# A change to a kernel

A Trainium2 kernel in raw Bass. Each change is traced through the code before it is run; then its result is given, and at the end why.

## The inputs

From the reference program:

~~~python
kernel_name = 'mk_seq_postln_d1_jaxref_r8_d7ed37'
~~~

The reference program's inputs, by name, type and shape:

~~~text
L0_attn_x: float32 [4, 1024, 128]
L0_attn_W_in: float32 [128, 416]
L0_attn_conv_k: float32 [4, 1, 160]
L0_attn_theta: float32 [1, 1, 32, 4, 8]
L0_attn_decay_slopes: float32 [28]
L0_attn_anchor_slopes: float32 [4]
L0_attn_score_scale: float32 [32]
L0_attn_W_re: float32 [4, 4]
L0_attn_W_im: float32 [4, 4]
L0_attn_norm_scale: float32 [8]
L0_attn_W_out: float32 [128, 128]
L0_ffn_router_w: float32 [8, 128]
L0_ffn_w_fc: float32 [8, 512, 128]
L0_ffn_w_proj: float32 [8, 128, 512]
L0_ffn_shared_fc: float32 [512, 128]
L0_ffn_shared_proj: float32 [128, 512]
~~~

## The kernel

This version passes the check below. Parts that the changes do not touch are left out, as marked.

~~~python
from contextlib import ExitStack
import concourse.bass as bass
from concourse import mybir
ALU = mybir.AluOpType
ACT = mybir.ActivationFunctionType
AX = mybir.AxisListType
F32 = mybir.dt.float32
F32R = mybir.dt.float32r
I32 = mybir.dt.int32
U32 = mybir.dt.uint32
P = 128
D = 128
B, L = 4, 1024
TPB = L // P
NT = B * TPB
K, H, M, KQ = 32, 4, 8, 4
REP = K // KQ
KH = K * H
HM = H * M
NF = KH * M
TAPS = 4
HALO = TAPS - 1
E, FF = 8, 512
FC = FF // P
NE = E + 1
GT = 4
BLANK = 4
KG = 64
GK = KH // KG
U = 4
NG = NT // GT
NTOK = B * L
SG = NG // 2
NCONST = 22 + GK * M + KG + TAPS * KH
ROWS = 256
TILES = (2 * NTOK + E * (ROWS - 1)) // ROWS
REGION = NTOK
TABLE = E * REGION + E * ROWS
RW = D + 2
NOWHERE = 1 << 20
ROUND = 12582912.0
TURN = 6.283185
HALF_PI = 1.5707963267948966
EPS = 1e-5
def build(nc, x, x_T, w_mem, w_query, consts, dist, tabs, W_out, router_T, w_up, w_down, out):
    ctx = ExitStack()
    def sb(name, shape, dt=F32):
        return ctx.enter_context(nc.sbuf_tensor(name, shape, dt))
    with ctx:
        x_tok = sb("x_tok", [P, NT, D])
        y_all = sb("y_all", [P, NT, KH])
        ident = sb("ident", [P, P])
        tri = sb("tri", [P, P])
        w_out = sb("w_out", [P, D])
        routerT = sb("routerT", [P, E])
        rows = sb("rows", [P, P + NT])
        table = nc.dram_tensor("table_scratch", (TABLE, RW), F32, kind="Internal").ap()
        pick_dram = nc.dram_tensor("pick_scratch", (2 * NTOK, D), F32, kind="Internal").ap()
        memory(nc, x_T, w_mem, w_query, consts, dist, tabs, W_out, router_T, x,
               x_tok, y_all, ident, tri, rows, w_out, routerT, table)
        mixture(nc, x_tok, y_all, ident, tri, rows, w_out, routerT, w_up, w_down, table, pick_dram, out)
def memory(nc, x_T, w_mem, w_query, consts_d, dist_d, tabs, W_out, router_T, x,
           x_tok, y_all, ident, tri, rows, w_out, routerT, table):
    with ExitStack() as c:
        def sb(name, shape, dt=F32):
            return c.enter_context(nc.sbuf_tensor("memory_" + name, shape, dt))
        def ps(name, shape):
            return c.enter_context(nc.psum_tensor("memory_" + name, shape, F32))
        def sem(name):
            return c.enter_context(nc.semaphore("memory_" + name))
        QK = KQ * HM
        Q = P // 4
        xT = sb("xT", [P, B, HALO + L])
        w_in = sb("w_in", [P, KH + K])
        wq_raw = sb("wq_raw", [P, 2, QK])
        consts = sb("consts", [P, NCONST])
        theta4 = sb("theta4", [P, GK, M])
        dist = sb("dist", [P, L])
        wconv = sb("wconv", [P, TAPS, KH])
        wq = sb("wq", [P, 2, QK])
        wq_t = sb("wq_t", [P, 2, QK])
        th_f = sb("th_f", [P, GK, KG * M])
        coef = sb("coef", [P, 2, H])
        ncoef = sb("ncoef", [P, 2, H])
        half_pi = sb("half_pi", [P, 1])
        warm = sb("warm", [P, 1])
        sp = sb("sp", [P, 8])
        zs = sb("zs", [P, HALO + L])
        lp = sb("lp", [P, L])
        pT = sb("pT", [P, L])
        den = sb("den", [P, L])
        one_row = sb("one_row", [P, L // 2])
        p_tok = sb("p_tok", [P, TPB, B, K])
        blank = sb("blank", [P, BLANK, RW])
        inv_den = sb("inv_den", [P, TPB, B, K])
        k_val = sb("k_val", [P, 2, GT * P])
        feat = sb("feat", [P, U, 2, NF])
        query = sb("query", [P, 2, 2, 2 * QK])
        prod = sb("prod", [P, 2, NF])
        y_raw = sb("y_raw", [P, 2, B, KH])
        one_hot = sb("one_hot", [P, 2, Q])
        carry_row = sb("carry_row", [P, 2, 512])
        ph = ps("ph", [P, NF])
        nsum = ps("nsum", [P, 2 * NF])
        pkq = ps("pkq", [P, GT * P])
        total = ps("total", [P, 512])
        x_in = [sem(f"x_in{c}") for c in range(3)]
        w_arrived = sem("w_arrived")
        consts_in = sem("consts_in")
        wq_in = sem("wq_in")
        dist_in = [sem(f"dist_in{h}") for h in range(2)]
        tabs_in = sem("tabs_in")
        later_in = sem("later_in")
        halo_set = sem("halo_set")
        dchain = sem("dchain")
        pchain = sem("pchain")
        soft_in = sem("soft_in")
        soft_exp = sem("soft_exp")
        coef_done = sem("coef_done")
        th_made = sem("th_made")
        th_scaled = sem("th_scaled")
        wconv_made = sem("wconv_made")
        wq_made = sem("wq_made")
        z_done = sem("z_done")
        z_kept = sem("z_kept")
        lp_ready = sem("lp_ready")
        p_exp = sem("p_exp")
        p_turned = sem("p_turned")
        p_kept = sem("p_kept")
        den_done = sem("den_done")
        den_turned = sem("den_turned")
        den_kept = sem("den_kept")
        inverted = sem("inverted")
        k_done = sem("k_done")
        k_kept = sem("k_kept")
        q_done = sem("q_done")
        q_kept = sem("q_kept")
        ph_done = sem("ph_done")
        rnd_done = sem("rnd_done")
        frac_done = sem("frac_done")
        abs_done = sem("abs_done")
        feat_done = sem("feat_done")
        wfeat_done = sem("wfeat_done")
        carry_due = sem("carry_due")
        carried = [sem(f"carried{b}") for b in range(B)]
        sum_done = sem("sum_done")
        prod_done = sem("prod_done")
        hot_set = sem("hot_set")
        total_done = sem("total_done")
        total_kept = sem("total_kept")
        red_done = sem("red_done")
        y_done = sem("y_done")
        warmed = sem("warmed")
        blanked = sem("blanked")
        table_set = sem("table_set")
        block = c.enter_context(nc.Block())
        HL = L // 2
        FILLS = TABLE // (P * BLANK)
        CHUNKS = ((0, 256), (256, 512), (512, 1024))
        KW = 2 * P
        z_at = (ph[:, 0:256], nsum[:, 0:256], nsum[:, 512:1024])
        p_at = (nsum[:, 1024:1280], pkq[:, 0:256], pkq[:])
        def halves(i):
            return min(4 + i // 2 + 1, 2 * TPB)
        INVERT = {4: 0, 8: 1, 12: 2, 16: 3, 20: 4, 24: 5, 28: 6, 30: 7}
        slope, score, taps_s = consts[:, 0:1], consts[:, 1:2], consts[:, 2:6]
        norm8, diag8 = consts[:, 6:14], consts[:, 14:22]
        theta_c = consts[:, 22:22 + GK * M]
        band = consts[:, 22 + GK * M:22 + GK * M + KG]
        taps_row = consts[:, NCONST - TAPS * KH:].rearrange("p (t c) -> p t c", t=TAPS)
        @block.sync
        def _(s):
            s.dma_start(w_in[:], w_mem).then_inc(w_arrived, 16)
            a, e = CHUNKS[0]
            s.dma_start(xT[:, :, HALO + a:HALO + e], x_T[:, :, a:e]).then_inc(x_in[0], 16)
            s.dma_start(dist[:, 0:e], dist_d[:, 0:e]).then_inc(dist_in[0], 16)
            s.dma_start(ident[:], tabs[:, 0:P]).then_inc(tabs_in, 16)
            s.dma_start(tri[:], tabs[:, P:2 * P]).then_inc(tabs_in, 16)
            s.dma_start(wq_raw[:], w_query).then_inc(wq_in, 16)
            for n in range(1, 3):
                a, e = CHUNKS[n]
                s.dma_start(xT[:, :, HALO + a:HALO + e], x_T[:, :, a:e]).then_inc(x_in[n], 16)
            s.dma_start(dist[:, CHUNKS[0][1]:], dist_d[:, CHUNKS[0][1]:]).then_inc(dist_in[1], 16)
            s.dma_start(rows[:], tabs[:, 2 * P:]).then_inc(later_in, 16)
            s.dma_start(w_out[:], W_out).then_inc(later_in, 16)
            s.dma_start(routerT[:], router_T).then_inc(later_in, 16)
            for b in range(B):
                s.wait_ge(ph_done, GT * (b + 1))
                s.dma_start(x_tok[:].rearrange("p (j b) d -> p b j d", b=B)[:, b],
                            x[b].rearrange("(j p) d -> p j d", p=P)).then_inc(later_in, 16)
            s.wait_ge(blanked, 1)
            for n in range(FILLS):
                s.wait_ge(ph_done, min(NT, 17 + n // 5))
                s.dma_start(table[n * P * BLANK:(n + 1) * P * BLANK, :].rearrange("(p r) c -> p r c", p=P), blank[:]
                            ).then_inc(table_set, 16)
            s.wait_ge(later_in, 16 * (B + 3))
            s.wait_ge(table_set, 16 * FILLS)
        @block.scalar
        def _(act):
            act.dma_start(consts[:], consts_d).then_inc(consts_in, 16)
            def keep_z(n):
                act.wait_ge(z_done, n + 1)
                a, e = CHUNKS[n]
                nc.scalar.copy(zs[:, HALO + a:HALO + e], z_at[n]).then_inc(z_kept, 1)
            def exp_p(n):
                act.wait_ge(lp_ready, n + 1)
                a, e = CHUNKS[n]
                nc.scalar.activation(pT[:, a:e], lp[:, a:e], ACT.Exp).then_inc(p_exp, 1)
            def keep_p(n):
                act.wait_ge(p_turned, n + 1)
                a, e = CHUNKS[n]
                nc.scalar.copy(p_tok[:, a // P:e // P].rearrange("p j b k -> p (j b k)"), p_at[n]).then_inc(p_kept, 1)
            def k_part(j):
                act.wait_ge(k_done, 2 * j + 2)
                nc.scalar.copy(k_val[:, j % 2, :], pkq[:]).then_inc(k_kept, 2)
            def k_half(j, h):
                act.wait_ge(k_done, 2 * j + h + 1)
                act.wait_ge(ph_done, GT * (j - 2) + 2 * h + 2)
                nc.scalar.copy(k_val[:, j % 2, h * KW:(h + 1) * KW], pkq[:, 0:KW]).then_inc(k_kept, 1)
            def q_part(n):
                act.wait_ge(q_done, n + 1)
                if n >= 2:
                    act.wait_ge(prod_done, 4 * (n - 1))
                nc.scalar.copy(query[:, n % 2].rearrange("p u c -> p (u c)"), pkq[:]).then_inc(q_kept, 1)
            def rounding(i):
                act.wait_ge(ph_done, i + 1)
                if i >= U:
                    act.wait_ge(sum_done, 2 * (i - U) + 2)
                nc.scalar.activation(feat[:, i % U, 0], ph[:], ACT.Copy, bias=ROUND).then_inc(rnd_done, 1)
            def sine(i):
                act.wait_ge(frac_done, i + 1)
                nc.scalar.activation(feat[:, i % U, 1], feat[:, i % U, 0], ACT.Abs).then_inc(abs_done, 1)
                nc.scalar.activation(feat[:, i % U, 0], feat[:, i % U, 0], ACT.Sin, scale=TURN)
            def cosine(i):
                act.wait_ge(abs_done, i + 1)
                nc.scalar.activation(feat[:, i % U, 1], feat[:, i % U, 1], ACT.Sin, scale=-TURN, bias=half_pi[:]
                                     ).then_inc(feat_done, 1)
            def keep_total(n):
                act.wait_ge(total_done, 2 * n + 2)
                nc.scalar.copy(carry_row[:, n % 2], total[:]).then_inc(total_kept, 1)
            act.wait_ge(soft_in, 1)
            nc.scalar.activation(sp[:, 1:2], sp[:, 0:1], ACT.Exp).then_inc(soft_exp, 1)
            keep_z(0)
            k_part(0)
            exp_p(0)
            nc.scalar.activation(warm[:], half_pi[:], ACT.Sin).then_inc(warmed, 1)
            act.wait_ge(warmed, 1)
            rounding(0)
            keep_p(0)
            keep_z(1)
            keep_z(2)
            sine(0)
            rounding(1)
            cosine(0)
            q_part(0)
            k_part(1)
            sine(1)
            rounding(2)
            cosine(1)
            for i in range(NT):
                j, b = i // B, i % B
                if b % 2 == 0 and i:
                    q_part(i // 2)
                if i + 3 < NT:
                    rounding(i + 3)
                if i + 2 < NT:
                    sine(i + 2)
                    cosine(i + 2)
                if b % 2 == 0 and j + 2 < TPB:
                    k_half(j + 2, b // 2)
                if i in (4, 6):
                    keep_p(i // 2 - 1)
                if b % 2 == 1 and j + 1 < TPB:
                    keep_total(i // 2)
                if i == 0:
                    exp_p(1)
                    exp_p(2)
            nc.scalar.activation(warm[:], half_pi[:], ACT.Silu)
        @block.gpsimd
        def _(pool):
            n = [0]
            def link(ins):
                n[0] += 1
                ins.then_inc(pchain, 1)
                pool.wait_ge(pchain, n[0])
            pool.wait_ge(consts_in, 16)
            pool.wait_ge(th_scaled, 1)
            nc.gpsimd.tensor_tensor(th_f[:].rearrange("p g (k m) -> p g k m", m=M),
                                    band.unsqueeze(1).unsqueeze(3).broadcast_to([P, GK, KG, M]),
                                    theta4[:].unsqueeze(2).broadcast_to([P, GK, KG, M]), ALU.mult
                                    ).then_inc(th_made, 1)
            pool.wait_ge(coef_done, 1)
            pool.wait_ge(wq_in, 16)
            def by_h(v):
                return v.unsqueeze(1).unsqueeze(3).broadcast_to([P, KQ, H, M])
            def qhm(v):
                return v.rearrange("p (q h m) -> p q h m", q=KQ, h=H)
            re, im = qhm(wq_raw[:, 0]), qhm(wq_raw[:, 1])
            nc.gpsimd.tensor_tensor(qhm(wq[:, 0]), im, by_h(ncoef[:, 0]), ALU.mult)
            nc.gpsimd.tensor_tensor(qhm(wq_t[:, 0]), re, by_h(ncoef[:, 1]), ALU.mult)
            nc.gpsimd.tensor_tensor(qhm(wq[:, 1]), re, by_h(coef[:, 0]), ALU.mult)
            link(nc.gpsimd.tensor_tensor(qhm(wq_t[:, 1]), im, by_h(ncoef[:, 1]), ALU.mult))
            nc.gpsimd.tensor_tensor(wq[:], wq[:], wq_t[:], ALU.add).then_inc(wq_made, 1)
            def weigh(i):
                j, b = i // B, i % B
                pool.wait_ge(feat_done, i + 1)
                pool.wait_ge(p_kept, 1 if j < 2 else 2 if j < 4 else 3)
                pv = p_tok[:, j, b, :].unsqueeze(2).broadcast_to([P, K, HM])
                for h in range(2):
                    v = feat[:, i % U, h].rearrange("p (k c) -> p k c", k=K)
                    last = nc.gpsimd.tensor_tensor(v, v, pv, ALU.mult)
                last.then_inc(wfeat_done, 1)
            def carry(i):
                b = i % B
                pool.wait_ge(wfeat_done, i + 1)
                pool.wait_ge(total_kept, (i - B) // 2 + 1)
                nc.gpsimd.sem_inc(carry_due, 1)
                pool.dma_start(feat[0:1, i % U].rearrange("p h (c n) -> p (h c) n", n=512),
                               carry_row[b % 2:P:Q, (i // 2) % 2, :],
                               accum_op=ALU.add).then_inc(carried[b], 16)
            def scale(j):
                pool.wait_ge(red_done, GT * (j + 1))
                pool.wait_ge(inverted, j + 1)
                nc.gpsimd.tensor_tensor(
                    y_all[:, GT * j:GT * j + GT, :].rearrange("p b (k h) -> p b k h", h=H),
                    y_raw[:, j % 2].rearrange("p b (k h) -> p b k h", h=H),
                    inv_den[:, j].unsqueeze(3).broadcast_to([P, B, K, H]), ALU.mult).then_inc(y_done, 1)
            for i in range(NT):
                weigh(i)
                if i >= B:
                    carry(i)
                if i % B == 3 and i > B:
                    scale(i // B - 1)
            scale(TPB - 1)
            pool.wait_ge(y_done, TPB)
        @block.tensor
        def _(pe):
            def scores(n):
                pe.wait_ge(x_in[n], 16)
                a, e = CHUNKS[n]
                for b in range(B):
                    last = nc.tensor.matmul(z_at[n][b * K:(b + 1) * K], w_in[:, KH:KH + K],
                                            xT[:, b, HALO + a:HALO + e], start=True, stop=True)
                last.then_inc(z_done, 1)
            def value(j):
                if j:
                    pe.wait_ge(q_kept, 1)
                for t in range(TAPS):
                    last = nc.tensor.matmul(pkq[:], wconv[:, t, :], xT[:, :, j * P + t:j * P + t + P],
                                            start=(t == 0), stop=(t == TAPS - 1))
                last.then_inc(k_done, 2)
            def value_half(i):
                j, h = i // B + 2, (i % B) // 2
                pe.wait_ge(x_in[1 if j < 4 else 2], 16)
                pe.wait_ge(q_kept, i // 2 + 1)
                for t in range(TAPS):
                    last = nc.tensor.matmul(pkq[:, 0:KW], wconv[:, t, :],
                                            xT[:, 2 * h:2 * h + 2, j * P + t:j * P + t + P],
                                            start=(t == 0), stop=(t == TAPS - 1))
                last.then_inc(k_done, 1)
            def turn_p(n):
                pe.wait_ge(p_exp, n + 1)
                if n:
                    pe.wait_ge(k_kept, halves(2 * n + 2))
                a, e = CHUNKS[n]
                for t in range(a, e, P):
                    last = nc.tensor.transpose(p_at[n][:, t - a:t - a + P], pT[:, t:t + P], ident[:])
                last.then_inc(p_turned, 1)
            def turn_den(h):
                pe.wait_ge(den_done, h + 1)
                pe.wait_ge(k_kept, halves(6 * h + 2))
                for t in range(0, HL, P):
                    last = nc.tensor.transpose(pkq[:, t:t + P], den[:, h * HL + t:h * HL + t + P], ident[:])
                last.then_inc(den_turned, 1)
            def queries(n):
                pe.wait_ge(k_kept, halves(2 * n - 2) if n else 2)
                if n:
                    pe.wait_ge(q_kept, n)
                if n in (3, 4):
                    pe.wait_ge(p_kept, n - 1)
                elif n in (2, 5):
                    pe.wait_ge(den_kept, n // 2)
                pe.wait_ge(x_in[0 if n < 4 else 1 if n < 8 else 2], 16)
                for u in range(2):
                    j, b = (2 * n + u) // B, (2 * n + u) % B
                    last = nc.tensor.matmul(pkq[:, u * KW:(u + 1) * KW], xT[:, b, HALO + j * P:HALO + (j + 1) * P],
                                            wq[:].rearrange("p i c -> p (i c)"), start=True, stop=True)
                last.then_inc(q_done, 1)
            def phases(i):
                j, b = i // B, i % B
                if b == 0:
                    pe.wait_ge(k_kept, 2 * j + 2)
                if i:
                    pe.wait_ge(frac_done, i)
                for g in range(GK):
                    v = slice(g * KG, (g + 1) * KG)
                    last = nc.tensor.matmul(ph[:, g * 512:(g + 1) * 512], k_val[v, j % 2, b * P:(b + 1) * P],
                                            th_f[v, g, :], start=True, stop=True)
                last.then_inc(ph_done, 1)
            def totals(i):
                b = i % B
                pe.wait_ge(wfeat_done, i + 1)
                if i >= B:
                    pe.wait_ge(carried[b], 16 * (i // B))
                if i == 0:
                    pe.wait_ge(hot_set, 1)
                elif b % 2 == 0:
                    pe.wait_ge(total_kept, i // 2)
                for q in range(4):
                    last = nc.tensor.matmul(total[q * Q:(q + 1) * Q, :], one_hot[:, b % 2, :],
                                            feat[:, i % U, q // 2, (q % 2) * 512:(q % 2) * 512 + 512],
                                            start=(b % 2 == 0), stop=(b % 2 == 1))
                last.then_inc(total_done, 1)
            def sums(i):
                b = i % B
                pe.wait_ge(wfeat_done, i + 1)
                if i >= B:
                    pe.wait_ge(carried[b], 16 * (i // B))
                for h in range(2):
                    if i:
                        pe.wait_ge(prod_done, 2 * i - 1 + h)
                    for q in range(2):
                        o = h * NF + q * 512
                        last = nc.tensor.matmul(nsum[:, o:o + 512], tri[:], feat[:, i % U, h, q * 512:(q + 1) * 512],
                                                start=True, stop=True)
                    last.then_inc(sum_done, 1)
            pe.wait_ge(w_arrived, 16)
            scores(0)
            pe.wait_ge(halo_set, 1)
            pe.wait_ge(wconv_made, 1)
            value(0)
            pe.wait_ge(z_kept, 1)
            pe.wait_ge(th_made, 1)
            phases(0)
            pe.wait_ge(tabs_in, 32)
            turn_p(0)
            scores(1)
            scores(2)
            phases(1)
            pe.wait_ge(wq_made, 1)
            queries(0)
            value(1)
            phases(2)
            pe.wait_ge(p_kept, 1)
            pe.wait_ge(z_kept, 3)
            for i in range(NT):
                j, b = i // B, i % B
                if i + 3 < NT:
                    phases(i + 3)
                if b % 2 == 0 and j + 2 < TPB:
                    value_half(i)
                if b % 2 == 1 and i + 1 < NT:
                    queries((i + 1) // 2)
                if j + 1 < TPB:
                    totals(i)
                sums(i)
                if i in (4, 6):
                    turn_p(i // 2 - 1)
                elif i in (2, 8):
                    turn_den(i // 8)
        @block.vector
        def _(dve):
            n = [0]
            def link(ins):
                n[0] += 1
                ins.then_inc(dchain, 1)
                dve.wait_ge(dchain, n[0])
            nc.vector.memset(half_pi[:], HALF_PI)
            nc.vector.memset(xT[:, :, 0:HALO], 0.0)
            nc.vector.memset(one_row[:], 1.0)
            nc.vector.memset(one_hot[:], 0.0).then_inc(dchain, 1)
            dve.wait_ge(dchain, 1)
            for u in range(2):
                last = nc.vector.memset(one_hot[:, u, u:u + 1], 1.0)
            last.then_inc(hot_set, 1)
            nc.vector.memset(blank[:], 0.0).then_inc(dchain, 1)
            dve.wait_ge(dchain, 2)
            n[0] = 2
            nc.vector.memset(blank[:, :, D:D + 1].bitcast(U32), NOWHERE).then_inc(blanked, 1)
            nc.vector.memset(zs[:, 0:HALO], 0.0).then_inc(halo_set, 1)
            dve.wait_ge(halo_set, 1)
            dve.wait_ge(consts_in, 16)
            link(nc.vector.tensor_scalar(sp[:, 2:3], slope, -1.0, None, ALU.mult))
            nc.vector.tensor_tensor(sp[:, 0:1], slope, sp[:, 2:3], ALU.min).then_inc(soft_in, 1)
            nc.vector.tensor_scalar(theta4[:].rearrange("p g m -> p (g m)"), theta_c, 0.15915494309189535, None,
                                    ALU.mult).then_inc(th_scaled, 1)
            link(nc.vector.tensor_tensor(coef[:].rearrange("p i h -> p (i h)"), norm8, diag8, ALU.mult))
            nc.vector.tensor_scalar(ncoef[:], coef[:], -1.0, None, ALU.mult).then_inc(coef_done, 1)
            dve.wait_ge(w_arrived, 16)
            nc.vector.tensor_tensor(wconv[:], taps_row, w_in[:, 0:KH].unsqueeze(1).broadcast_to([P, TAPS, KH]),
                                    ALU.mult).then_inc(wconv_made, 1)
            dve.wait_ge(soft_exp, 1)
            ex, zt, z2, acc = sp[:, 1:2], sp[:, 3:4], sp[:, 4:5], sp[:, 5:6]
            link(nc.vector.tensor_scalar(zt, ex, 2.0, None, ALU.add))
            link(nc.vector.reciprocal(z2, zt))
            link(nc.vector.tensor_tensor(zt, z2, ex, ALU.mult))
            link(nc.vector.tensor_tensor(z2, zt, zt, ALU.mult))
            link(nc.vector.tensor_scalar(acc, z2, 1.0 / 17, 1.0 / 15, ALU.mult, ALU.add))
            for k in (13, 11, 9, 7, 5, 3, 1):
                link(nc.vector.tensor_scalar(acc, acc, z2, 1.0 / k, ALU.mult, ALU.add))
            link(nc.vector.tensor_scalar(acc, acc, zt, 2.0, ALU.mult, ALU.mult))
            link(nc.vector.tensor_scalar(sp[:, 6:7], slope, 0.0, None, ALU.max))
            link(nc.vector.tensor_scalar(sp[:, 7:8], acc, sp[:, 6:7], -1.0, ALU.add, ALU.mult))
            def logits(n):
                dve.wait_ge(z_kept, n + 1)
                a, e = CHUNKS[n]
                link(nc.vector.tensor_scalar(lp[:, a:e], zs[:, a:e], taps_s[:, 0:1], None, ALU.mult))
                for t in range(1, TAPS):
                    link(nc.vector.scalar_tensor_tensor(lp[:, a:e], zs[:, a + t:e + t], taps_s[:, t:t + 1],
                                                        lp[:, a:e], ALU.mult, ALU.add))
                link(nc.vector.tensor_scalar(lp[:, a:e], lp[:, a:e], score, 20.0, ALU.mult, ALU.min))
                link(nc.vector.tensor_scalar(lp[:, a:e], lp[:, a:e], -20.0, None, ALU.max))
                if n < 2:
                    dve.wait_ge(dist_in[n], 16)
                nc.vector.scalar_tensor_tensor(lp[:, a:e], dist[:, a:e], sp[:, 7:8], lp[:, a:e], ALU.mult, ALU.add
                                               ).then_inc(lp_ready, 1)
            def denominators(h):
                cols = slice(h * HL, (h + 1) * HL)
                dve.wait_ge(p_exp, h + 2)
                if h:
                    dve.wait_ge(den_done, 1)
                nc.vector.tensor_tensor_scan(den[:, cols], one_row[:], pT[:, cols],
                                             den[:, HL - 1:HL] if h else 0.0, ALU.mult, ALU.add).then_inc(den_done, 1)
            def keep_den(h):
                dve.wait_ge(den_turned, h + 1)
                nc.vector.tensor_scalar(inv_den[:, 4 * h:4 * h + 4].rearrange("p j b k -> p (j b k)"), pkq[:], 1e-4,
                                        None, ALU.max).then_inc(den_kept, 1)
            def invert(j):
                dve.wait_ge(den_kept, 1 + j // 4)
                v = inv_den[:, j].rearrange("p b k -> p (b k)")
                nc.vector.reciprocal(v, v).then_inc(inverted, 1)
            def fraction(i):
                dve.wait_ge(rnd_done, i + 1)
                v = feat[:, i % U, 0]
                nc.vector.scalar_tensor_tensor(v, v, -ROUND, ph[:], ALU.add, ALU.subtract).then_inc(frac_done, 1)
            def read_out(i):
# ... lines 537 to 541 left out
                for h in range(2):
                    dve.wait_ge(sum_done, 2 * i + 1 + h)
                    nv = nsum[:, h * NF:(h + 1) * NF].rearrange("p (q r c) -> p q r c", q=KQ, r=REP)
                    qv = query[:, (i // 2) % 2, i % 2, h * QK:(h + 1) * QK].rearrange("p (q c) -> p q c", q=KQ)
                    nc.vector.tensor_tensor(prod[:, h, :].rearrange("p (q r c) -> p q r c", q=KQ, r=REP),
                                            nv, qv.unsqueeze(2).broadcast_to([P, KQ, REP, HM]), ALU.mult
                                            ).then_inc(prod_done, 1)
            def reduce(i):
                j, b = i // B, i % B
                dve.wait_ge(prod_done, 2 * i + 2)
                if b == 0 and j >= 2:
                    dve.wait_ge(y_done, j - 1)
                nc.vector.tensor_reduce(y_raw[:, j % 2, b, :], prod[:].rearrange("p h (c m) -> p c h m", m=M),
                                        AX.XY, ALU.add).then_inc(red_done, 1)
# ... lines 556 to 560 left out
            logits(2)
            for i in range(NT):
                j, b = i // B, i % B
                if i + 3 < NT:
                    fraction(i + 3)
                read_out(i)
# ... lines 567 to 573 left out
def mixture(nc, x_tok, y_all, ident, tri, rows, w_out, routerT, w_up, w_down, table, pick_dram, out):
    with ExitStack() as ctx:
        w1 = ctx.enter_context(nc.sbuf_tensor("w1", [P, NE, FF], F32))
        w2 = ctx.enter_context(nc.sbuf_tensor("w2", [P, NE, FC, D], F32))
        expert = ctx.enter_context(nc.sbuf_tensor("expert", [1, TILES], I32))
        start = ctx.enter_context(nc.sbuf_tensor("start", [1, TILES], I32))
        dispatch(nc, x_tok, y_all, ident, tri, rows, w_out, routerT, w_up, w_down, w1, w2, expert, start, table)
        routed(nc, ident, w1, w2, expert, start, table, pick_dram)
        finish(nc, y_all, pick_dram, out)
def dispatch(nc, x_tok, y_all, ident, tri, rows, w_out, routerT, w_up, w_down, w1, w2, expert, start, table):
    MOST = REGION // ROWS
    with ExitStack() as c:
        def sb(name, shape, dt=F32):
            return c.enter_context(nc.sbuf_tensor("dispatch_" + name, shape, dt))
        def ps(name, shape):
            return c.enter_context(nc.psum_tensor("dispatch_" + name, shape, F32))
        def sem(name):
            return c.enter_context(nc.semaphore("dispatch_" + name))
        xrow = sb("xrow", [P, 2, NT, RW])
        x1T = sb("x1T", [P, NT, P])
        syT = sb("syT", [P, 2, GT * P])
        res = sb("res", [P, GT, D])
# ... lines 596 to 615 left out
        spot = sb("spot", [P, 2, GT])
        slot = sb("slot", [P, 2, NT], U32)
        steps = sb("steps", [P, MOST])
        fills = sb("fills", [P, E, MOST])
# ... lines 620 to 624 left out
        shid = sb("shid", [P, 2, FC, GT * P])
        pa = ps("pa", [P, GT * P])
        pb = ps("pb", [P, GT * D])
        px = ps("px", [P, GT * P])
        pl = ps("pl", [P, GT * E])
        pr = ps("pr", [P, GT * E + E])
        sph = [ps(f"sph{i}", [P, GT * P]) for i in range(2)]
        spo = ps("spo", [P, GT * D])
        shared_in = sem("shared_in")
        experts_in = sem("experts_in")
# ... lines 635 to 663 left out
        iota8 = rows[:, 0:E]
        token = rows[:, P:P + NT]
        def group(g):
            return slice(g * GT, (g + 1) * GT)
        @block.sync
        def _(sp):
            sp.dma_start(w1[:, E], w_up[:, E]).then_inc(shared_in, 16)
            sp.dma_start(w2[:, E], w_down[:, E]).then_inc(shared_in, 16)
            for h in range(2):
                v = slice(h * E // 2, (h + 1) * E // 2)
                sp.dma_start(w1[:, v], w_up[:, v]).then_inc(experts_in, 16)
                sp.dma_start(w2[:, v], w_down[:, v]).then_inc(experts_in, 16)
            sp.wait_ge(shared_in, 32)
            sp.wait_ge(experts_in, 64)
        @block.tensor
        def _(pe):
            def turn_y(g):
                pe.wait_ge(silu_done, g + 1)
                if g:
                    pe.wait_ge(yT_kept, g)
                for t in range(GT):
                    last = nc.tensor.transpose(pa[:, t * P:(t + 1) * P], y_all[:, g * GT + t, :], ident[:])
                last.then_inc(yT_done, 1)
            def project(g):
                pe.wait_ge(yT_kept, g + 1)
                if g:
                    pe.wait_ge(var_done, g)
                for t in range(GT):
                    last = nc.tensor.matmul(pb[:, t * D:(t + 1) * D], syT[:, g % 2, t * P:(t + 1) * P], w_out[:],
                                            start=True, stop=True)
                last.then_inc(proj_done, 1)
            def turn_x(g):
                pe.wait_ge(x1_done, g + 1)
                if g:
                    pe.wait_ge(xT_kept, g)
                for t in range(GT):
                    last = nc.tensor.transpose(px[:, t * P:(t + 1) * P], xrow[:, 0, g * GT + t, 0:D], ident[:])
                last.then_inc(xT_done, 1)
            def route(g):
                pe.wait_ge(xT_kept, g + 1)
                if g:
                    pe.wait_ge(log_kept, g)
                for t in range(GT):
                    last = nc.tensor.matmul(pl[:, t * E:(t + 1) * E], x1T[:, g * GT + t, :], routerT[:],
                                            start=True, stop=True)
                last.then_inc(log_done, 1)
            def rank(g):
# ... lines 711 to 719 left out
                nc.tensor.matmul(pr[:, 0:GT * E], ones[:],
                                 seen[:, g % 2].unsqueeze(1).broadcast_to([P, GT, E]), start=False, stop=True
                                 ).then_inc(rank_done, 1)
            def total():
                pe.wait_ge(seen_done, NG + 1)
                nc.tensor.matmul(pr[:, GT * E:], ones[:], seen[:, NG % 2], start=True, stop=True).then_inc(total_done, 1)
            def up(g, q):
                n = g * FC + q
                if n >= 2:
                    pe.wait_ge(rel_done, n - 1)
                if n == 0:
                    pe.wait_ge(shared_in, 32)
                nc.tensor.matmul(sph[q % 2][:], w1[:, E, q * P:(q + 1) * P],
                                 x1T[:, group(g), :].rearrange("p t c -> p (t c)"), start=True, stop=True
                                 ).then_inc(up_done, 1)
            def down(g, t):
                if t == 0:
                    pe.wait_ge(hid_done, g * FC + FC)
                    if g:
                        pe.wait_ge(added, g)
                for q in range(FC):
                    last = nc.tensor.matmul(spo[:, t * D:(t + 1) * D], shid[:, g % 2, q, t * P:(t + 1) * P],
                                            w2[:, E, q, :], start=(q == 0), stop=(q == FC - 1))
                if t == GT - 1:
                    last.then_inc(down_done, 1)
# ... lines 745 to 752 left out
            for g in range(NG):
# ... lines 754 to 773 left out
                else:
                    total()
                if g:
                    down(g - 1, 3)
# ... lines 778 to 780 left out
        def _(act):
            def silu(g):
                v = y_all[:, group(g), :]
                nc.scalar.activation(v, v, ACT.Silu).then_inc(silu_done, 1)
            def keep_y(g):
                act.wait_ge(yT_done, g + 1)
                if g >= 2:
                    act.wait_ge(proj_done, g - 1)
                nc.scalar.copy(syT[:, g % 2], pa[:]).then_inc(yT_kept, 1)
            def second_row(g):
                act.wait_ge(x1_done, g + 1)
                nc.scalar.copy(xrow[:, 1, group(g), 0:D], xrow[:, 0, group(g), 0:D]).then_inc(row_done, 1)
            def keep_x(g):
                act.wait_ge(xT_done, g + 1)
                nc.scalar.copy(x1T[:, group(g), :].rearrange("p t c -> p (t c)"), px[:]).then_inc(xT_kept, 1)
            def slope(g):
                act.wait_ge(gap_done, g + 1)
                nc.scalar.activation(ratio[:], gap[:], ACT.Tanh, scale=0.5).then_inc(ratio_done, 1)
            def relu(g, q):
                n = g * FC + q
                act.wait_ge(up_done, n + 1)
                if n >= 2:
                    act.wait_ge(hid_done, n - 1)
                nc.scalar.activation(srel[:, q % 2, :], sph[q % 2][:], ACT.Relu).then_inc(rel_done, 1)
            def square(g, q):
                act.wait_ge(rel_done, g * FC + q + 1)
                if g >= 2:
                    act.wait_ge(down_done, g - 1)
                nc.scalar.activation(shid[:, g % 2, q, :], srel[:, q % 2, :], ACT.Square).then_inc(hid_done, 1)
# ... lines 810 to 819 left out
            for g in range(NG):
# ... lines 821 to 835 left out
                square(g, 3)
        @block.gpsimd
        def _(pool):
            def inverse_root(g):
                pool.wait_ge(var_done, g + 1)
                nc.gpsimd.tensor_tensor(root[:], var[:], minus_half[:], ALU.pow).then_inc(root_done, 1)
            inverse_root(0)
            inverse_root(1)
            for g in range(NG):
                pool.wait_ge(row_done, g + 1)
                pool.wait_ge(weight_done, g + 1)
                pool.wait_ge(slot_done, g + 1)
                for n in range(g * GT, (g + 1) * GT):
                    for r in range(2):
                        if n == g * GT + 2 and r == 1 and g + 2 < NG:
                            inverse_root(g + 2)
                        nc.gpsimd.indirect_dma_start(
                            out=table, in_=xrow[:, r, n, :], in_offset=None,
                            out_offset=bass.IndirectOffsetOnAxis(ap=slot[:, r, n:n + 1], axis=0)
                        ).then_inc(sent[r], 16)
            for r in range(2):
                pool.wait_ge(sent[r], 16 * NT)
        @block.vector
        def _(dve):
            cnt = [0]
            def link(ins):
                cnt[0] += 1
                ins.then_inc(chain, 1)
                dve.wait_ge(chain, cnt[0])
# ... lines 865 to 887 left out
            def normalise(g):
                dve.wait_ge(root_done, g + 1)
                dve.wait_ge(var_done, g + 1)
                link(nc.vector.tensor_tensor(newton[:, 0], var[:], root[:], ALU.mult))
                link(nc.vector.scalar_tensor_tensor(newton[:, 1], newton[:, 0], -0.5, root[:], ALU.mult, ALU.mult))
                link(nc.vector.scalar_tensor_tensor(rstd[:], newton[:, 1], 1.5, root[:], ALU.add, ALU.mult))
                for t in range(GT):
                    last = nc.vector.tensor_scalar(xrow[:, 0, g * GT + t, 0:D], res[:, t, :], mv[:, t, 0:1],
                                                   rstd[:, t:t + 1], ALU.subtract, ALU.mult)
                last.then_inc(x1_done, 1)
# ... lines 898 to 913 left out
            def count(g):
                dve.wait_ge(sel_done, g + 1)
                link(nc.vector.tensor_reduce(part[:], sel[:, g % 2].rearrange("p t e -> p e t"), AX.X, ALU.add))
                nc.vector.tensor_tensor(seen[:, (g + 1) % 2], seen[:, g % 2], part[:], ALU.add).then_inc(seen_done, 1)
            def place(g):
                dve.wait_ge(rank_done, g + 1)
                link(nc.vector.tensor_tensor(base[:], pr[:, 0:GT * E].rearrange("p (t e) -> p t e", e=E),
                                             off[:].unsqueeze(1).broadcast_to([P, GT, E]), ALU.add))
                link(nc.vector.tensor_tensor(hit[:], base[:].unsqueeze(1).broadcast_to([P, 2, GT, E]), hot[:, g % 2],
                                             ALU.mult))
                link(nc.vector.tensor_reduce(spot[:], hit[:], AX.X, ALU.add))
                nc.vector.tensor_copy(slot[:, :, group(g)], spot[:]).then_inc(slot_done, 1)
            def weigh(g):
                dve.wait_ge(ratio_done, g + 1)
                nc.vector.tensor_scalar(xrow[:, 0, group(g), D + 1], ratio[:], 0.5, 0.5, ALU.mult, ALU.add)
                nc.vector.tensor_scalar(xrow[:, 1, group(g), D + 1], ratio[:], -0.5, 0.5, ALU.mult, ALU.add
                                        ).then_inc(weight_done, 1)
            def add_shared(g):
                dve.wait_ge(down_done, g + 1)
                nc.vector.tensor_tensor(y_all[:, group(g), :], spo[:].rearrange("p (t c) -> p t c", c=D),
                                        xrow[:, 0, group(g), 0:D], ALU.add).then_inc(added, 1)
# ... lines 935 to 975 left out
def routed(nc, ident, w1, w2, expert, start, table, pick_dram):
    HALVES = ROWS // P
    U = 4
    XU = 8
    with ExitStack() as c:
        def sb(name, shape, dt=F32):
            return c.enter_context(nc.sbuf_tensor("routed_" + name, shape, dt))
        def ps(name, shape):
            return c.enter_context(nc.psum_tensor("routed_" + name, shape, F32))
        def sem(name):
            return c.enter_context(nc.semaphore("routed_" + name))
# ... lines 987 to 992 left out
        ob = sb("ob", [P, U, HALVES, D])
        px = ps("px", [P, ROWS])
        ph = [ps(f"ph{i}", [P, FC * ROWS]) for i in range(2)]
        po = ps("po", [P, HALVES * D])
        loaded = [sem(f"loaded{u}") for u in range(XU)]
        scattered = [sem(f"scattered{u}") for u in range(U)]
# ... lines 999 to 1007 left out
        def tiles(front, body):
            front()
            for t in range(TILES):
                body(t, t % U)
        def beyond(t, n):
            return t + n >= TILES
        def early(t, n):
            return t < n
        def passes(t, u, each):
            return (16 * each // U) * (t - u) + 16 * each
        @block.sync
        def _(sp):
            def load(t, u):
                first = sp.value_load(start[0:1, t:t + 1], min_val=0, max_val=TABLE - ROWS)
                if not early(t, XU):
                    sp.wait_ge(scattered[u], passes(t - XU, u, HALVES))
                sp.dma_start(xg[:, t % XU], table[bass.ds(first, ROWS), :].rearrange("(h p) c -> p h c", p=P)
                             ).then_inc(loaded[t % XU], 16)
            tiles(lambda: None, load)
            for u in range(XU):
                sp.wait_ge(loaded[u], 16 * len(range(u, TILES, XU)))
        @block.gpsimd
        def _(pool):
            def body(t, u):
                pool.wait_ge(kept, t + 1)
                for h in range(HALVES):
                    nc.gpsimd.indirect_dma_start(
                        out=pick_dram, in_=ob[:, u, h, :], in_offset=None,
                        out_offset=bass.IndirectOffsetOnAxis(ap=xg[:, t % XU, h, D:D + 1].bitcast(U32), axis=0),
                        bounds_check=2 * NTOK - 1, oob_is_err=False).then_inc(scattered[u], 16)
            tiles(lambda: None, body)
            for u in range(U):
                pool.wait_ge(scattered[u], 16 * HALVES * len(range(u, TILES, U)))
        @block.tensor
        def _(pe):
            def turn(t, u):
                pe.wait_ge(loaded[t % XU], 16 * (t // XU) + 16)
                if not early(t, 1):
                    pe.wait_ge(x_kept, t)
                for h in range(HALVES):
                    last = nc.tensor.transpose(px[:, h * P:(h + 1) * P], xg[:, t % XU, h, 0:D], ident[:])
                last.then_inc(turned, 1)
            def up(t, u):
# ... lines 1051 to 1053 left out
                for q in range(FC):
                    if q % 2 == 0 and not early(t, 2):
                        pe.wait_ge(rel_done, 2 * (t - 2) + q // 2 + 1)
                    last = nc.tensor.matmul(ph[s][:, q * ROWS:(q + 1) * ROWS], w1c[:, u, q * P:(q + 1) * P], xs[:, s, :],
# ... lines 1058 to 1071 left out
            def front():
                turn(0, 0)
                turn(1, 1)
                up(0, 0)
            def body(t, u):
                if not beyond(t, 1):
                    up(t + 1, (u + 1) % U)
                if not beyond(t, 2):
                    turn(t + 2, (u + 2) % U)
                down(t, u)
            tiles(front, body)
        @block.scalar
        def _(act):
            def keep_x(t, u):
                act.wait_ge(turned, t + 1)
                if not early(t, 2):
                    act.wait_ge(up_done, 2 * (t - 2) + 2)
                nc.scalar.copy(xs[:, u % 2, :], px[:]).then_inc(x_kept, 1)
            def rectified(t, u):
                s = u % 2
                for h in range(2):
                    o = h * 2 * ROWS
                    act.wait_ge(up_done, 2 * t + h + 1)
                    if not early(t, 1):
                        act.wait_ge(hid_done, 2 * t + h - 1)
                    nc.scalar.activation(rel[:, h, :], ph[s][:, o:o + 2 * ROWS], ACT.Relu).then_inc(rel_done, 1)
            def squared(t, u):
                s = u % 2
                for h in range(2):
                    o = h * 2 * ROWS
                    act.wait_ge(rel_done, 2 * t + h + 1)
                    if h == 0 and not early(t, 2):
                        act.wait_ge(down_done, t - 1)
                    nc.scalar.activation(hid[:, s, o:o + 2 * ROWS], rel[:, h, :], ACT.Square).then_inc(hid_done, 1)
            def front():
                keep_x(0, 0)
                keep_x(1, 1)
                rectified(0, 0)
                squared(0, 0)
            def body(t, u):
                if not beyond(t, 1):
                    rectified(t + 1, (u + 1) % U)
                if not beyond(t, 2):
                    keep_x(t + 2, (u + 2) % U)
                if not beyond(t, 1):
                    squared(t + 1, (u + 1) % U)
# ... lines 1118 to 1120 left out
            def weights(t, u):
                e = dve.value_load(expert[0:1, t:t + 1], min_val=0, max_val=E - 1)
                if not early(t, U):
                    dve.wait_ge(down_done, t - U + 1)
                nc.vector.tensor_copy(w1c[:, u], w1[:, bass.ds(e, 1), :].rearrange("p o f -> p (o f)"))
                nc.vector.tensor_copy(w2c[:, u], w2[:, bass.ds(e, 1)].rearrange("p o c d -> p (o c) d")
                                      ).then_inc(w_ready, 1)
            def front():
                for t in range(3):
                    weights(t, t)
            def body(t, u):
                if not beyond(t, 3):
                    weights(t + 3, (u + 3) % U)
                dve.wait_ge(down_done, t + 1)
                if not early(t, U):
                    dve.wait_ge(scattered[u], passes(t - U, u, HALVES))
                for h in range(HALVES):
                    last = nc.vector.tensor_scalar(ob[:, u, h, :], po[:, h * D:(h + 1) * D], xg[:, t % XU, h, D + 1:D + 2],
                                                   None, ALU.mult)
                last.then_inc(kept, 1)
            tiles(front, body)
def finish(nc, y_all, pick_dram, out):
    with ExitStack() as c:
        def sb(name, shape, dt=F32):
            return c.enter_context(nc.sbuf_tensor("finish_" + name, shape, dt))
        def sem(name):
            return c.enter_context(nc.semaphore("finish_" + name))
        pick = sb("pick", [P, 2, NT, D])
        both = sb("both", [P, 2, GT, D])
        res = sb("res", [P, 2, GT, D])
# ... lines 1151 to 1171 left out
        def _(sp):
            def load(g):
                for r in range(2):
                    sp.dma_start(pick[:, r, g * GT:(g + 1) * GT, :],
                                 pick_dram[r * NTOK:(r + 1) * NTOK, :].rearrange("(p t) d -> p t d", p=P)
                                 [:, g * GT:(g + 1) * GT, :]).then_inc(picked[g], 16)
            def store(g):
                s = g % 2
                sp.wait_ge(xo_done, g + 1)
                sp.wait_ge(xo_part, g + 1)
                sp.dma_start(out[:, g * P:(g + 1) * P, :].rearrange("b p d -> p b d"), xo[:, s]).then_inc(stored[s], 16)
# ... lines 1183 to 1186 left out
            for i in range(2):
                sp.wait_ge(stored[i], 16 * NG // 2)
        @block.gpsimd
        def _(pool):
            for g in range(NG):
                pool.wait_ge(picked[g], 32)
                if g >= 2:
                    pool.wait_ge(res_done, g - 1)
                nc.gpsimd.tensor_tensor(both[:, g % 2], pick[:, 0, g * GT:(g + 1) * GT, :],
                                        pick[:, 1, g * GT:(g + 1) * GT, :], ALU.add).then_inc(both_done, 1)
        @block.scalar
# ... lines 1198 to 1213 left out
            def add(g):
                s = g % 2
                dve.wait_ge(both_done, g + 1)
                if g >= 2:
                    dve.wait_ge(xo_done, g - 1)
                    dve.wait_ge(xo_part, g - 1)
                nc.vector.tensor_tensor(res[:, s], both[:, s], y_all[:, g * GT:(g + 1) * GT, :], ALU.add
                                        ).then_inc(res_done, 1)
# ... lines 1222 to 1251 left out
def kernel(**inputs):
# ... lines 1253 to 1257 left out
    def flat(name):
        return np.asarray(inputs["L0_attn_" + name], np.float32)
    def ffn(name):
        return np.asarray(inputs["L0_ffn_" + name], np.float32)
    x, W_in, conv = flat("x"), flat("W_in"), flat("conv_k")[:, 0]
    consts = np.zeros((P, NCONST), np.float32)
    consts[:, 0] = np.tile(np.concatenate([flat("decay_slopes"), flat("anchor_slopes")]), B)
    consts[:, 1] = np.tile(flat("score_scale"), B)
    consts[:, 2:6] = np.tile(conv[:, KH:KH + K].T, (B, 1))
# ... lines 1267 to 1269 left out
    consts[:, 22:38] = np.tile(flat("theta").reshape(GK, KG, M).transpose(1, 0, 2).reshape(KG, GK * M), (2, 1))
    consts[:, 38:102] = np.tile(np.eye(KG), (2, 1))
    consts[:, 102:] = conv[:, 0:KH].reshape(TAPS * KH)
    pos = np.arange(L)
    tabs = np.zeros((P, 2 * P + P + NT), np.float32)
    tabs[:, 0:P] = np.eye(P)
    tabs[:, P:2 * P] = np.triu(np.ones((P, P)))
    tabs[:, 2 * P:3 * P] = np.arange(P)
    tabs[:, 3 * P:] = NT * np.arange(P)[:, None] + np.arange(NT)
    up = np.concatenate([ffn("w_fc"), ffn("shared_fc")[None]])
    down = np.concatenate([ffn("w_proj"), ffn("shared_proj")[None]])
# ... lines 1281 to 1294 left out
    args = [nc.dram_tensor(n, a.shape, mb.dt.float32, kind="ExternalInput").ap() for n, a in arrays.items()]
    out = nc.dram_tensor("out", (B, L, D), mb.dt.float32, kind="ExternalOutput").ap()
# ... lines 1297 to 1300 left out
~~~

## The check

Each version is built for the chip and then run in the instruction-level simulator with its race detector on. The run must end, and the outputs must be finite and agree with the reference within bounds. A version can fail by a data race, a semaphore race, a deadlock, NaN or inf, wrong values, a read of memory that it has not written, or a refusal by the build. The simulator fills memory that was never written with NaN and refuses most reads of bytes that still belong to an earlier tile. The race detector takes semaphore waits and drains, with what follows from them, as order. Queue order serves between TensorE's matmuls and transposes, except in the row-tile case below; on another engine it does not order a compute instruction's write after an earlier compute instruction's read, whatever the distance. It also counts as data races, when nothing orders them, two engines on one PSUM bank and 32-partition quadrant, reads included; two matmuls from different row tiles of one tiling mode into one bank and quadrant; and two Pool instructions in which different Q7 cores both read or both write the same 16 partitions, the cores being counted from each operand's start partition. A wait on an engine's compute instruction covers its earlier compute instructions. Most reads of SBUF or PSUM bytes last written under another tensor's name are refused, padding included.

## Change 1, to the kernel above

~~~diff
--- before.py
+++ after.py
@@ -70,6 +70,7 @@
             return c.enter_context(nc.semaphore("memory_" + name))
         QK = KQ * HM
         Q = P // 4
+        KW = 2 * P
         xT = sb("xT", [P, B, HALO + L])
         w_in = sb("w_in", [P, KH + K])
         wq_raw = sb("wq_raw", [P, 2, QK])
@@ -99,11 +100,12 @@
         prod = sb("prod", [P, 2, NF])
         y_raw = sb("y_raw", [P, 2, B, KH])
         one_hot = sb("one_hot", [P, 2, Q])
-        carry_row = sb("carry_row", [P, 2, 512])
+        carry_row = sb("carry_row", [P, 2, KW])
+        last_rows = sb("last_rows", [P, B, NF])
         ph = ps("ph", [P, NF])
         nsum = ps("nsum", [P, 2 * NF])
         pkq = ps("pkq", [P, GT * P])
-        total = ps("total", [P, 512])
+        total = ps("total", [P, KW])
         x_in = [sem(f"x_in{c}") for c in range(3)]
         w_arrived = sem("w_arrived")
         consts_in = sem("consts_in")
@@ -148,6 +150,7 @@
         hot_set = sem("hot_set")
         total_done = sem("total_done")
         total_kept = sem("total_kept")
+        row_kept = sem("row_kept")
         red_done = sem("red_done")
         y_done = sem("y_done")
         warmed = sem("warmed")
@@ -157,7 +160,6 @@
         HL = L // 2
         FILLS = TABLE // (P * BLANK)
         CHUNKS = ((0, 256), (256, 512), (512, 1024))
-        KW = 2 * P
         z_at = (ph[:, 0:256], nsum[:, 0:256], nsum[:, 512:1024])
         p_at = (nsum[:, 1024:1280], pkq[:, 0:256], pkq[:])
         def halves(i):
@@ -235,6 +237,12 @@
                 act.wait_ge(abs_done, i + 1)
                 nc.scalar.activation(feat[:, i % U, 1], feat[:, i % U, 1], ACT.Sin, scale=-TURN, bias=half_pi[:]
                                      ).then_inc(feat_done, 1)
+            def last_row(i):
+                b = i % B
+                act.wait_ge(sum_done, 2 * i + 1)
+                if i >= B:
+                    act.wait_ge(carried[b], 32 * (i // B))
+                nc.scalar.copy(last_rows[96:P, b, :], nsum[96:P, 0:NF]).then_inc(row_kept, 1)
             def keep_total(n):
                 act.wait_ge(total_done, 2 * n + 2)
                 nc.scalar.copy(carry_row[:, n % 2], total[:]).then_inc(total_kept, 1)
@@ -272,6 +280,8 @@
                     keep_p(i // 2 - 1)
                 if b % 2 == 1 and j + 1 < TPB:
                     keep_total(i // 2)
+                if j + 1 < TPB:
+                    last_row(i)
                 if i == 0:
                     exp_p(1)
                     exp_p(2)
@@ -315,8 +325,12 @@
                 pool.wait_ge(wfeat_done, i + 1)
                 pool.wait_ge(total_kept, (i - B) // 2 + 1)
                 nc.gpsimd.sem_inc(carry_due, 1)
-                pool.dma_start(feat[0:1, i % U].rearrange("p h (c n) -> p (h c) n", n=512),
+                pool.dma_start(feat[0:1, i % U, 1].rearrange("p (c n) -> p c n", n=KW),
                                carry_row[b % 2:P:Q, (i // 2) % 2, :],
+                               accum_op=ALU.add).then_inc(carried[b], 16)
+                pool.wait_ge(row_kept, i - B + 1)
+                nc.gpsimd.sem_inc(carry_due, 1)
+                pool.dma_start(feat[0:1, i % U, 0], last_rows[P - 1:P, b, :],
                                accum_op=ALU.add).then_inc(carried[b], 16)
             def scale(j):
                 pool.wait_ge(red_done, GT * (j + 1))
@@ -401,24 +415,26 @@
                 b = i % B
                 pe.wait_ge(wfeat_done, i + 1)
                 if i >= B:
-                    pe.wait_ge(carried[b], 16 * (i // B))
+                    pe.wait_ge(carried[b], 32 * (i // B))
                 if i == 0:
                     pe.wait_ge(hot_set, 1)
                 elif b % 2 == 0:
                     pe.wait_ge(total_kept, i // 2)
                 for q in range(4):
                     last = nc.tensor.matmul(total[q * Q:(q + 1) * Q, :], one_hot[:, b % 2, :],
-                                            feat[:, i % U, q // 2, (q % 2) * 512:(q % 2) * 512 + 512],
+                                            feat[:, i % U, 1, q * KW:(q + 1) * KW],
                                             start=(b % 2 == 0), stop=(b % 2 == 1))
                 last.then_inc(total_done, 1)
             def sums(i):
                 b = i % B
                 pe.wait_ge(wfeat_done, i + 1)
                 if i >= B:
-                    pe.wait_ge(carried[b], 16 * (i // B))
+                    pe.wait_ge(carried[b], 32 * (i // B))
                 for h in range(2):
                     if i:
                         pe.wait_ge(prod_done, 2 * i - 1 + h)
+                        if h == 0 and i <= NT - B:
+                            pe.wait_ge(row_kept, i)
                     for q in range(2):
                         o = h * NF + q * 512
                         last = nc.tensor.matmul(nsum[:, o:o + 512], tri[:], feat[:, i % U, h, q * 512:(q + 1) * 512],
~~~

### Trace

1. The diff, in order.
   - `KW = 2 * P` (256) moves up.
   - `carry_row` shrinks to [P, 2, 256]. `last_rows` [P, 4, 1024] is new in SBUF.
   - `total` shrinks to [P, 256] in PSUM. Semaphore `row_kept` is new.
   - `last_row(i)` is new on ScalarE: it waits on `sum_done` and `carried[b]`, then copies `nsum[96:P, 0:NF]` to `last_rows[96:P, b, :]`. It is called for i = 0..27.
   - `carry(i)` becomes two accumulating DMAs, cosine half from `carry_row`, sine half from `last_rows[P-1:P]`, each +16 on `carried[b]`.
   - `totals` reads only `feat[.., 1, ..]` in 256-column pieces, and waits 32 per round.
   - `sums` waits 32 per round, and for h == 0 on `row_kept >= i` while i <= 28.

2. Values. NF is 1024, so the four pieces q*256 cover the cosine half. `one_hot[:, b % 2, :]` puts the column sum of piece q on partition 32q + b%2, which `carry_row[b % 2:P:Q, ...]` reads as [4, 256]. The destination `feat[0:1, i % U, 1]` rearranged is [1, 4, 256], in the same order. For the sine half, `tri` is upper triangular ones, so row 127 of `nsum` is the sum over all 128 rows, the incoming carry on row 0 included. Source and destination are both [1, 1024]. The arithmetic holds.

3. Space. The outer tensors take 16384 + 16384 + 512*3 + 32 + 640 = 34976 bytes per partition. The memory stage comes to about 133660 with `last_rows` at 16384 and `carry_row` at 2048. The total of about 168.6 KB is well under 208 KiB. PSUM is 2 + 4 + 1 + 1 banks as before. ScalarE may read PSUM and write SBUF, and partitions 96..127 are one quadrant on both sides, so the operands are legal.

4. Who writes `last_rows` before its read? `carry(4)` waits `row_kept >= 1`, which is `last_row(0)`, and reads b = 0. `carry(17)` waits 14, which is `last_row(13)`, b = 1. `carry(31)` waits 28, which is `last_row(27)`, b = 3. Partition 127 lies in 96..127. The bytes are written under their own name. Overwriting: `last_row(4)` rewrites b = 0 after `carried[0] >= 32`, so both DMAs of `carry(4)` have landed. Closed.

5. Can the shared `carried[b]` be met by mixed increments? Each round adds 32 and waiters ask for the full 32k. The next round's first DMA waits on `total_kept`, which follows `totals(i)`, and that had waited for 32k. For odd b, `keep_total` runs before `last_row(i)` on ScalarE, so `carry(i + 4)` may already add to the semaphore when `last_row(i)` waits; but every increment of the awaited round had arrived before `total_kept`, and values only rise. Closed.

6. Is there a cycle through `row_kept`? `sums(1)` waits 1. ScalarE reaches `last_row(0)` after `rounding(3)` (`ph_done >= 4`, `phases(3)` at the start of PE trip 0), `sine(2)` (`frac_done >= 3`), and `k_half(2, 0)` (`value_half(0)` in trip 0). All precede `sums(0)` on PE or need only earlier work. `last_row(0)` then needs `sum_done >= 1`, and `sums(0)` does not wait on it. Middle, i = 13: `sums(13)` waits 13, or `last_row(12)`; ScalarE trip 12 needs `phases(15)` and `sums(12)`, both issued before it. Last: `sums(28)` waits 28, exactly the 28 calls made; 29 and above do not wait. `exp_p(1)` now follows `last_row(0)`, but `turn_p(1)` comes only in PE trip 4. No cycle appears.

7. Does PE overwrite `nsum` under the new read? `sums(i + 1)`, h = 0, waits `row_kept >= i + 1` for i up to 27, so `last_row(i)` is finished before banks 0 and 1 of `nsum` are written. The h = 1 matmuls use banks 2 and 3, a different place. Closed.

8. Does any other engine touch those banks while ScalarE reads them? VectorE does, in `read_out(i)`: `dve.wait_ge(sum_done, 2 * i + 1 + h)` with h = 0, then `tensor_tensor(prod[:, 0, :] ..., nv, ...)`, where `nv` is `nsum[:, 0:NF]` on all 128 partitions. ScalarE in `last_row(i)` waits `sum_done >= 2 * i + 1`. Both are released by the same increment and both read `nsum` banks 0 and 1 in partitions 96..127. The Trainium skill's PSUM page says that ScalarE-read against VectorE-read on one bank and quadrant collides, and that colliding readers mostly get wrong data. The check counts reads as well.

9. Does something order the pair at i = 0? VectorE before ScalarE would need a wait on `prod_done >= 1`, or on a later VectorE increment, reached before `last_row(0)`. ScalarE's `q_part` waits on `prod_done` only for n >= 2, and its earlier waits in trip 0 are `ph_done` 4 and 2, `frac_done` 3, `abs_done` 3 and `k_done`. The `frac_done` value is produced by `fraction(2)`, ahead of `read_out(0)`. PE's `sums(0)` and everything before it wait on no `prod_done`. ScalarE's `sum_done >= 1` says nothing of VectorE's product for tile 0. ScalarE before VectorE would need `row_kept` or a later ScalarE increment. `row_kept` is waited on only by Pool and by `sums`. `fraction(3)` needs `rnd_done >= 4`, given by `rounding(3)`, issued before `last_row(0)`. Part of `read_out` is left out (lines 537 to 541), but it is unchanged by the diff and so cannot wait on `row_kept`.

10. A middle trip, i = 12, for the same pair. `last_row(12)` waits `sum_done >= 25` and `carried[0] >= 96`; the product waits `sum_done >= 25`. Before it in trip 12, `q_part(6)` waits `prod_done >= 20`, which covers tiles 0..9. `rounding(15)` asks `sum_done >= 24`, and PE's `sums(11)` h = 1 had waited `prod_done >= 22`. `sums(12)` h = 0 waits `prod_done >= 23`, the h = 0 product of tile 11. The product for tile 12 is number 25, which none of these reach. Trip 27 is the same, with `sum_done >= 55` on both sides. The pair is unordered in all 28 trips.

11. Weighing. Values, space, slots, counts and progress all close. One fault remains, present on every schedule: ScalarE's copy from `nsum[96:P, 0:NF]` and VectorE's product from `nsum[:, 0:NF]` read the same two banks and quadrant with nothing between them. It arises first at tile 0. The forecast is a data race in its PSUM bank form, reported by the race detector before any output is compared.

Verdict before the run: it fails with a data race (chance of passing: 4 in 100).

### Result

The version failed with a data race.

~~~text
PsumBankConflict: PSUM bank conflict (core 0): Activation READ(memory_nsum) and the earlier DVE READ(memory_nsum) both use PSUM bank 2, partitions 96-127, and nothing orders them: the earlier instruction is DVE instruction #56 and engine Activation is only synchronized with DVE instructions through #47.
Prior Instruction I-1928 : DVE TensorTensor wait:S[memory_sum_done]>=1 out=[dt.float32@memory_prod_set:[[2048, 128], [1, 1024]]] in=[dt.float32@memory_nsum_set:[[2048, 128], [1, 1024]], dt.float32@memory_query_set:[[1024, 128], [32, 4], [0, 8], [1, 32]]] op=AluOpType.mult  update:S[memory_prod_done]++1
Current Instruction I-261 : ACT TensorCopy wait:S[memory_sum_done]>=1 out=[dt.float32@memory_last_rows_set+393216:[[4096, 32], [1, 1024]]] in=[dt.float32@memory_nsum_set+196608:[[2048, 32], [1, 1024]]]  update:S[memory_row_kept]++1
~~~

## Trying a fix

Steps 8 to 10 found this. DVE instruction #56 (I-1928) is the tile 0 product, and I-261 is `last_row(0)`; Activation knows DVE only through #47. `last_row` must wait for that tile's h = 0 product. `sums(i + 1)` already orders the next product through `row_kept`.

~~~diff
--- before.py
+++ after.py
@@ -241,4 +241,5 @@
                 b = i % B
                 act.wait_ge(sum_done, 2 * i + 1)
+                act.wait_ge(prod_done, 2 * i + 1)
                 if i >= B:
                     act.wait_ge(carried[b], 32 * (i // B))
~~~

`prod_done >= 2 * i + 1` is the h = 0 product of tile i, so both reads of banks 2 and 3 are ordered in all 28 trips. The h = 1 product uses other banks. The new risk is a cycle: `read_out(i)` needs `rounding(i + 3)`, `q_part(i // 2)` and `sums(i)`, all issued before or independent of `last_row(i)`, and `exp_p(1)` likely serves only later work. Left-out VectorE lines and a fault hidden so far keep some doubt. Chance of passing: 87 in 100.

The patched version passed the check.

The run confirms that the added wait orders the pair and that no cycle or hidden fault shows in simulation; the patched version was not run on a chip. The patch cures the fault: the copy now starts only after the h = 0 product of its tile has completed. The older `sum_done` wait in `last_row` is now implied. That `read_out(i)` needs `q_part(i // 2)` is a guess at left-out lines 537 to 541.

## Why change 1 failed

The deciding rule is in the check's text and on the Trainium skill's PSUM page: two engines on one bank and quadrant collide, two reads included. Before the change VectorE was the only reader of `nsum` in the tile loop, and `sum_done` and `prod_done` ordered it against TensorE's writes. That page measured a hardware error and mostly wrong data for colliding readers, so a chip would be harmed when the reads overlap; this kernel on a chip is not run.

The trace in hindsight. The forecast was right. Steps 8 and 9 decided it: the common `sum_done` value, then no ordering at tile 0. The result confirms that pair.

Step 5 is false in "so `carry(i + 4)` may already add". `carry(i + 4)` waits `wfeat_done` at i + 5. That needs `feat_done` at i + 5, from `cosine(i + 4)`, which ScalarE issues in trip i + 2, after `last_row(i)`. The step's conclusion stands.

The placing of `fraction(2)` in step 9 rests on left-out lines. Step 10's later tiles were not reported, since the message stops at tile 0. The patched version bears out the closures on space, slots, counts and progress in simulation. The trace named no second fault.

To carry over. When a change adds a second engine's read of a PSUM tile, look for every access by another engine to the same bank and 32-partition quadrant, reads and other columns of the bank included, and find what orders each against the new read. Two waits on the same producer's increment alone do not order the two readers.
